# A change to a kernel

A Trainium2 kernel in raw Bass. Each change is traced through the code before it is run; then its result is given, and at the end why.

## The inputs

From the reference program:

~~~python
kernel_name = 'mk_conv_seq_d2_conv_nchw512_101b3e'
~~~

The reference program's inputs, by name, type and shape:

~~~text
x: float32 [8, 512, 32, 32]
L0_conv_gn_w: float32 [512]
L0_conv_gn_b: float32 [512]
L0_conv_qkv_w: float32 [1536, 512]
L0_conv_qkv_b: float32 [1536]
L0_conv_proj_w: float32 [512, 512]
L0_conv_proj_b: float32 [512]
L1_conv_wq: float32 [512, 512]
L1_conv_wk: float32 [512, 512]
L1_conv_wv: float32 [512, 512]
L1_conv_wo: float32 [512, 512]
L1_conv_ln_w: float32 [512]
L1_conv_ln_b: float32 [512]
~~~

## The kernel

This version passes the check below. Parts that the changes do not touch are left out, as marked.

~~~python
from contextlib import ExitStack
from dataclasses import dataclass
import numpy as np
import concourse.bass as bass
from concourse import mybir
ALU = mybir.AluOpType
ACT = mybir.ActivationFunctionType
F32 = mybir.dt.float32
F32R = mybir.dt.float32r
AX_X = mybir.AxisListType.X
P = 128
HALF = 512
BATCH, C, N = 8, 512, 1024
CT = C // P
NT = N // P
HEADS, HD = 8, 64
PAIRS = HEADS // 2
# ... lines 18 to 26 left out
ALL_HEADS, ALL_PAIRS = BATCH * HEADS, BATCH * PAIRS
STEPS = NT
TILES = ALL_HEADS * STEPS
# ... lines 30 to 40 left out
def parts_by_step():
    at = {}
    def put(h, s, u, parts=HALF_UNITS):
        at.setdefault((h, s), []).append((u, parts))
# ... lines 45 to 67 left out
    return at
PARTS = parts_by_step()
UNITS = {at: [u for u, parts in us if 1 in parts] for at, us in PARTS.items()}
UNIT_ORDER = PROLOGUE + [u for h in range(ALL_HEADS) for s in range(STEPS) for u in UNITS.get((h, s), [])] + EPILOGUE
# ... lines 72 to 76 left out
W_SLOTS = 2
# ... lines 78 to 84 left out
def max_tile(h, s):
    if s < AHEAD:
        return h, NT - AHEAD + s
    return (h + 1, s - AHEAD) if h + 1 < ALL_HEADS else None
# ... lines 89 to 92 left out
def bank_events():
    events, at, last = [], 0, {}
    def take(e, closed=None):
        if e not in last:
            events.append((e, closed))
        last[e] = at
    for u in PROLOGUE:
        at += 12
        take(u)
    for h in range(ALL_HEADS):
        for s in range(STEPS):
            block = max_tile(h, s)
            at += 7
            if block:
                take(("m", *block, 0), before(h, s))
            for u, parts in PARTS.get((h, s), []):
                at += {"g": 1, "vt": 2}.get(u[0], 6 * len(parts))
                take(u)
            at += 5
            if block:
                take(("m", *block, 1))
    for u in EPILOGUE:
        at += 12
        take(u)
    return events, last
def assign_banks():
    events, end = bank_events()
    until, holder, bank, had = [0] * BANKS, [None] * BANKS, {}, {}
    for e, closed in events:
        open_banks = [i for i in range(BANKS) if closed is None or holder[i] not in UNITS.get(closed, [])]
# ... lines 123 to 138 left out
def attention_layer(nc, x, w_pieces, bias_half, bias_v, bias_o, gn_wb, x1, consts):
# ... lines 140 to 147 left out
    xs = sb("x_tiles", [P, CT, N])
# ... lines 149 to 154 left out
    v1 = sb("v_high", [P, 2, NT, 3, HD], F32R)
    v2 = sb("v_low", [P, 2, NT, 3, HD], F32R)
# ... lines 157 to 164 left out
    mcol = sb("row_max", [P, 2, 2, NT])
    mtop = sb("row_max_top", [P, 2, NT], F32R)
# ... lines 167 to 173 left out
    dcol = sb("den_columns", [P, 2, NT])
    rcol = sb("rec_columns", [P, 2, NT])
# ... lines 176 to 180 left out
    raw2 = xs[:, :, :].rearrange("p c n -> p (c n)").rearrange("p (w m o) -> p w m o", w=2, m=CT)
# ... lines 182 to 220 left out
    def place(w):
# ... lines 222 to 227 left out
        return (xs[:, 2 * i, 0:HALF], xs[:, 2 * i, HALF:N].bitcast(F32R), xs[:, 2 * i + 1, 0:HALF].bitcast(F32R))
    def place_use(w):
        return (w, 1) if w < EARLY else (EARLY + (w - EARLY) % 2, (w - EARLY) // 2 + 1)
    def tensor(pe, then):
        mm = nc.tensor.matmul
        def max_count(h, i, n):
            return (h * NT + i) * 2 + n + 1
# ... lines 235 to 250 left out
        def project(u, parts):
# ... lines 252 to 254 left out
            slot = m % W_SLOTS
            high, low = (oh, ol) if u[0] == "o" else (hh, hl)
            if 0 in parts:
# ... lines 258 to 260 left out
                else:
                    pe.wait_ge(s_w[slot], 32 * (m // W_SLOTS))
# ... lines 263 to 267 left out
            for c in [2 * part + j for part in parts for j in range(2)]:
# ... lines 269 to 271 left out
                w1, w2 = wh[:, slot, c * P:(c + 1) * P], wl[:, slot, c * P:(c + 1) * P]
                mm(fill[:, :], w1, high[:, c, cols], start=(c == 0), stop=False)
                mm(fill[:, :], w1, low[:, c, cols], start=False, stop=False)
# ... lines 275 to 277 left out
        def turn_v(u):
# ... lines 279 to 281 left out
            for j in range(NT // 2):
# ... lines 283 to 323 left out
        def scores(h, s):
# ... lines 325 to 327 left out
            else:
                pe.wait_ge(s_mx, 2 * (NT - AHEAD))
# ... lines 330 to 366 left out
        def step(h, s):
# ... lines 368 to 374 left out
            for u, parts in PARTS.get((h, s), []):
# ... lines 376 to 391 left out
        for h in range(ALL_HEADS):
# ... lines 393 to 397 left out
        def last_output(t, out):
            m = PIECES.index(("o", BATCH - 1, t))
            slot = m % W_SLOTS
            pe.wait_ge(s_w[slot], 32 * (m // W_SLOTS))
            pe.wait_ge(s_ol, ALL_PAIRS)
            pe.wait_ge(s_oh, ALL_PAIRS)
            for i in range(2):
                cols = slice(i * HALF, (i + 1) * HALF)
                for c in range(CT):
                    w1, w2 = wh[:, slot, c * P:(c + 1) * P], wl[:, slot, c * P:(c + 1) * P]
# ... lines 408 to 411 left out
        then(pe, last_output)
    def scalar(act, then):
# ... lines 414 to 465 left out
        def normed_full(b, t):
            act.wait_ge(s_gab, b + 1)
            a, c = gs[:, 6, t:t + 1], gs[:, 7, t:t + 1]
            nc.scalar.activation(xs[:, t, :], xs[:, t, :], ACT.Identity, bias=c, scale=a).then_inc(s_h32, 1)
        def normed_high(b, t):
# ... lines 471 to 476 left out
            nc.scalar.activation(hh[:, t, :], xs[:, t, :], ACT.Copy).then_inc(s_hh, 1)
# ... lines 478 to 487 left out
        def step(h, s):
# ... lines 489 to 492 left out
            for u in UNITS.get((h, s), []):
# ... lines 494 to 505 left out
            if h == ALL_HEADS - 2:
# ... lines 507 to 517 left out
        for h in range(ALL_HEADS):
# ... lines 519 to 521 left out
        then(act, lambda: o_high(ALL_PAIRS - 1))
    def vector(dve, then):
        stt, tt = nc.vector.scalar_tensor_tensor, nc.vector.tensor_tensor
        def split_low(w):
            raw, high, low = place(w)
            dve.wait_ge(s_rawh, w + 1)
            tt(low, raw, high.bitcast(F32), ALU.subtract).then_inc(s_rawl, 1)
# ... lines 529 to 532 left out
        def normed_first(t):
            nc.vector.tensor_scalar(xs[:, t, :], xs[:, t, :], gs[:, 6, t:t + 1], gs[:, 7, t:t + 1], ALU.mult,
                                    ALU.add).then_inc(s_f32, 1)
        def reduce_max(h, i, n):
            m = (h * NT + i) * 2 + n
            dve.wait_ge(s_max, m + 1)
            nc.vector.reduce_max(mcol[:, h % 2, n, i:i + 1], max_bank(h, i, n)[:, :], AX_X).then_inc(s_mx, 1)
        def top_of_halves(h, i):
            blocks = slice(4 * i, 4 * i + 4)
            dve.wait_ge(s_mx, (h * NT + 4 * i + 4) * 2)
# ... lines 543 to 578 left out
        def last_residual(t, out):
            dve.wait_ge(s_unit, unit(("o", BATCH - 1, t, 1)))
            dve.wait_ge(s_xin[t], xin(("r", BATCH - 1)))
            stt(out=xs[:, t, :], in0=out, scalar=bo[:, t:t + 1], in1=xs[:, t, :],
                op0=ALU.add, op1=ALU.add).then_inc(s_x1, 2)
        def residual(u):
# ... lines 585 to 588 left out
            stt(out=xs[:, t, cols], in0=fill_of(u)[:, :], scalar=bo[:, t:t + 1], in1=xs[:, t, cols],
# ... lines 590 to 621 left out
        def tile_stats(b, t):
# ... lines 623 to 625 left out
            for i in range(2):
                nc.vector.bn_stats(bst[:, i, :], xs[:, t, i * HALF:(i + 1) * HALF]).then_inc(s_bn, 1)
# ... lines 628 to 630 left out
        def normed_low(b, t):
            dve.wait_ge(s_hh, bt((b, t)))
            tt(hl[:, t, :], xs[:, t, :], hh[:, t, :].bitcast(F32), ALU.subtract).then_inc(s_hl, 1)
# ... lines 634 to 641 left out
        def step(h, s):
# ... lines 643 to 655 left out
            if t > 0:
                for u in UNITS.get(behind, []):
# ... lines 658 to 673 left out
            if t - 1 >= (ALL_HEADS - 2) * STEPS and t - 1 < (ALL_HEADS - 1) * STEPS:
# ... lines 675 to 703 left out
        for h in range(ALL_HEADS):
# ... lines 705 to 707 left out
        reciprocal(ALL_HEADS - 1)
        then(dve, lambda: o_low(ALL_PAIRS - 1), last_residual)
    def gpsimd(pool, then):
        def normalise(h):
            a = h % 2
            rows = slice(a * HD, (a + 1) * HD)
# ... lines 714 to 717 left out
            nc.gpsimd.tensor_tensor(on[rows, :], nd[rows, a, :], on[rows, :], ALU.mult).then_inc(s_on, 1)
        def rstd(b):
            pool.wait_ge(s_gst, gst((b, "var")))
            if b > 0:
                pool.wait_ge(s_on, HEADS * (b - 1) + 4)
            nc.gpsimd.tensor_tensor(gs[:, 5, :], gs[:, 4, :], gs[:, 0, :], ALU.pow).then_inc(s_rstd, 1)
# ... lines 724 to 730 left out
        rstd(0)
        for h in range(1, ALL_HEADS):
            b = h // HEADS + 1
            if h % HEADS == 5 and b < BATCH:
                rstd(b)
            normalise(h - 1)
        normalise(ALL_HEADS - 1)
        then(pool)
    def sync(sp, early, then, raw4):
# ... lines 740 to 746 left out
        def store_split(w):
            _, high, low = place(w)
# ... lines 749 to 751 left out
            sp.dma_start(to[1], low.bitcast(F32)).then_inc(s_split[place_use(w)[0]], 16)
        def load_piece(m):
            slot = m % W_SLOTS
# ... lines 755 to 761 left out
            sp.dma_start(wh[:, slot, :].bitcast(F32), src[0]).then_inc(s_w[slot], 16)
            sp.dma_start(wl[:, slot, :].bitcast(F32), src[1]).then_inc(s_w[slot], 16)
# ... lines 764 to 788 left out
        def rec_to_rows(h):
            a = h % 2
            sp.wait_ge(s_rrow[a], 16 * (h // 2 + 1))
            if h > 1:
                sp.wait_ge(s_ol, h // 2)
            sp.dma_start(on[a * HD:(a + 1) * HD, :], rrow[a:a + 1, :].broadcast_to([HD, N])).then_inc(s_rb[a], 16)
        def load_x(b, t):
# ... lines 796 to 800 left out
            sp.dma_start(xs[:, t, :], x[b, t * P:(t + 1) * P, :]).then_inc(s_xin[t], 16)
        def load_residual(b, t):
            if b + 1 < BATCH:
                sp.wait_ge(s_hl, bt((b + 1, t)))
            else:
                sp.wait_ge(s_raw2l, 2 * CT)
            sp.dma_start(xs[:, t, :], x[b, t * P:(t + 1) * P, :]).then_inc(s_xin[t], 16)
        def store(b, t):
            sp.wait_ge(s_x1, oo(("o", b, t, 1)))
            sp.dma_start(x1[b, t * P:(t + 1) * P, :], xs[:, t, :]).then_inc(s_xout[t], 16)
# ... lines 811 to 813 left out
        def step(h, s):
            here = UNITS.get((h, s), [])
# ... lines 816 to 829 left out
            if h > 0:
# ... lines 831 to 834 left out
                if s == 5:
                    rec_to_rows(h - 1)
# ... lines 837 to 849 left out
            if h == ALL_HEADS - 2 and s == 1:
                early(sp)
            if h == ALL_HEADS - 3 and s == 0:
# ... lines 853 to 856 left out
            if h % HEADS == 6 and s == 2 and h // HEADS + 1 < BATCH:
                for t in range(CT):
                    load_residual(h // HEADS, t)
        for t in range(CT):
            load_x(0, t)
        sp.dma_start(bh[:, :], bias_half).then_inc(s_par, 16)
        sp.dma_start(bv, bias_v).then_inc(s_par, 16)
        sp.dma_start(bo, bias_o).then_inc(s_par, 16)
        sp.dma_start(par[:, 2:4, :], gn_wb).then_inc(s_par, 16)
        for w in range(EARLY):
            load_raw(w)
        for w in range(EARLY):
            store_split(w)
        for u in PROLOGUE:
            if u[0] in ("k", "q"):
                twins(u)
            if u[0] in ("v", "k", "q") and u[-1] == 1:
                load_piece(PIECES.index(piece_of(u)) + W_SLOTS)
            if u == ("q", 0, 1):
                load_raw(EARLY)
        max_to_row(0, 0)
        for h in range(ALL_HEADS):
# ... lines 879 to 888 stand in the diff
    FIRST.append(FirstLayer(
        ctx, dict(tensor=tensor, scalar=scalar, vector=vector, gpsimd=gpsimd, sync=sync),
        dict(tiles=tiles, wv_p=wv_p, wo_p=wo_p),
        dict(s_sc=s_sc, s_pl=s_pl, s_plu=s_plu, s_mx=s_mx, s_nd=s_nd, s_kql=s_kql, s_vl=s_vl, s_ol=s_ol,
             s_oh=s_oh, s_on=s_on, s_x1=s_x1, s_unit=s_unit, s_mrow=s_mrow, s_raw2l=s_raw2l, s_raw2h=s_raw2h,
             stored=tokens_before, residual_done=lambda t: oo(("o", BATCH - 1, t, 1)),
             units_read=(kq(("q", ALL_PAIRS - 1, 1)), vt(("vt", ALL_PAIRS - 1, 1))),
             turned=unit(("vt", ALL_PAIRS - 1, 1)))))
    places.close()
TOP = 256
RT = TOP // P
LN_EPS = 1e-5
TOP_SCALE = C ** -0.5
CLIP = 80.0
FINITE = 3.4028234663852886e38
def batch(b):
    return b if 0 <= b < BATCH else None
def batches_of(i):
    return [batch(b) for b in (i + 2, i + 1, i, i - 1)]
BF16, U32 = mybir.dt.bfloat16, mybir.dt.uint32
ROUNDS = range(-2, BATCH + 1)
def round_order(i):
# ... lines 911 to 924 stand in the diff
                 ("s", b), ("e", 0, c), ("e", 1, c), ("at", b), ("e", 2, c), ("u", b)]
    else:
        order = [("q", b), ("id", a), ("k", b), ("e", 3, before), ("qt", b), ("kt", b), ("x", 0, c), ("x", 1, c),
                 ("x", 2, c), ("x", 3, c), ("xs", a), ("s", b), ("e", 0, c), ("at", b), ("e", 1, c), ("u", b),
                 ("e", 2, c)]
    if i == BATCH:
        order.append(("e", 3, c))
    return [u for u in order if u[-1] is not None]
SPLIT1 = ("qt", "kt", "at", "xs")
UNITS1 = [u for i in ROUNDS for u in round_order(i)]
# ... lines 935 to 947 stand in the diff
    return slot, last
SLOT1, HOLDER1 = tile_slots()
def top_layer(nc, x1, y, raw4, ln_wb, shapes_only, ident):
    first = FIRST.pop()
    mem, told = first.shared, first.signals
    with first.ctx as ctx:
        def sb(name, shape, dt=F32):
            return ctx.enter_context(nc.sbuf_tensor(name, shape, dt))
        def sem(name):
            return ctx.enter_context(nc.semaphore(name))
        def flat(ap):
            return ap.rearrange("p a b -> p (a b)")
        def whole(ap):
            return ap.rearrange("p a b c -> p (a b c)")
        changed = [sb(f"x_changed{i}", [P, RT, C]) for i in range(2)]
        ys, xr = sb("y_tiles", [P, 2, N]), sb("x1_again", [P, 2, N])
        wq, wk = (sb(n, [P, 2, CT, C], F32R) for n in ("wq_parts", "wk_parts"))
        x1_tiles, ww = [], []
        for i in range(2):
            x1_tiles.append(sb(f"x1_full{i}", [P, 2, N]))
            ww.append(sb(f"w_part{i}", [P, CT, C], F32R))
        x1f = [x1_tiles[i][:, j, :] for i in range(2) for j in range(2)]
        sel, flags = sb("chosen", [P, NT, TOP], F32R), sb("flags", [P, N])
        xsp, lnb = sb("x_chosen_parts", [P, 2, CT, TOP], F32R), sb("ln_weight_bias", [P, 2, C])
        back, xrow = [], []
        for i in range(2):
            back.append(sb(f"x_back{i}", [P, NT // 2, C]))
# ... lines 975 to 986 left out
        xl = sb("x_low", [P, CT, N], F32R)
        ranks, lower = sb("rank_numbers", [P, TOP]), sb("lower_tokens", [P, P])
        equal = sb("equal_flags", [P, P])[:, :].bitcast(BF16).rearrange("p (i x) -> p i x", i=2)
        imp, impf = sb("importance", [P, 2, NT]), sb("importance_finite", [P, NT], U32)
        cnt, st = sb("counts", [P, 5, NT]), sb("ln_parts", [P, 2, 6])
        mv, rs, sm = sb("ln_mean_var", [P, RT, 2]), sb("ln_rstd", [P, 3, RT]), sb("softmax_small", [P, 4, RT])
        idf, idx, carry = sb("id_full", [P, RT]), sb("id_whole", [P, 3, RT], U32), sb("carry1", [P, 1])
        numb = sb("token_numbers", [P, NT], F32R)
# ... lines 995 to 1016 left out
        im = Count([(k, b) for b in ALL for k in ("probe", "zero", "guard")])
        cn = Count([(k, b) for b in ALL for k in [("c", t) for t in range(NT)] + ["s1", "s2"]])
# ... lines 1019 to 1021 left out
        sf = Count([(k, b) for b in ALL for k in ("scale", "probe", "zero", "guard", "clip", "max", "neg", "recip",
                                                   "norm0", "norm1")])
        def slot(u):
            return ring[:, SLOT1[u], :]
        def second_tensor(pe, last_output):
            mm, tr = nc.tensor.matmul, nc.tensor.transpose
            def free(u):
                w = HOLDER1[u]
                if w is None:
                    if SLOT1[u] < 2:
                        pe.wait_ge(told["s_pl"], TILES)
                    elif SLOT1[u] == 2:
                        pe.wait_ge(told["s_mx"], 2 * NT * ALL_HEADS)
                        pe.wait_ge(told["s_nd"], 2 * ALL_HEADS)
# ... lines 1036 to 1038 left out
                else:
                    b = w[-1]
                    if w[0] == "t":
                        pe.wait_ge(a_sq, NT * b + 2 * w[1] + 2)
# ... lines 1043 to 1046 left out
                    elif w[0] == "rows":
                        pe.wait_ge(d_cnt, cn((("c", NT - 1), b)))
                    elif w[0] == "id":
# ... lines 1050 to 1062 left out
                return slot(u)
            def to_tokens(u):
                _, i, b = u
                out = free(u)
# ... lines 1067 to 1074 left out
            def turn_back(u):
                _, c, b = u
                out = free(u)
                for n in range(NT):
                    if c == 0 and n % (NT // 2) == 0:
                        pe.wait_ge(s_back[n // (NT // 2)], 16 * (b + 1))
                    done = tr(out[:, n * P:(n + 1) * P], back[n // (NT // 2)][:, n % (NT // 2), c * P:(c + 1) * P],
                              ident[:, :])
                done.then_inc(s_unit, 1)
            def output(u):
                _, t, b = u
                out = free(u)
# ... lines 1087 to 1098 left out
            def spread_importance(u):
                out = free(u)
                pe.wait_ge(d_imp, im(("guard", u[1])))
                for t in range(NT):
                    done = tr(out[:, t * P:(t + 1) * P], imp[:, 1, t:t + 1].broadcast_to([P, P]), ident[:, :])
                done.then_inc(s_unit, 1)
            def chosen_numbers(u):
                out = free(u)
                pe.wait_ge(d_set, 4)
                pe.wait_ge(d_sel, u[1] + 1)
                for t in range(NT):
                    done = mm(out[:, 0:TOP], numb[:, t:t + 1].broadcast_to([P, P]), sel[:, t, :],
                              start=(t == 0), stop=(t == NT - 1))
                done.then_inc(s_unit, 1)
            def to_channels(u, src):
                out = free(u)
# ... lines 1115 to 1119 left out
            def product(u):
                out = free(u)
# ... lines 1122 to 1131 left out
            def project(u, w):
                out = free(u)
                pe.wait_ge(d_lo, lo(("xs", u[1])))
# ... lines 1135 to 1141 left out
            def top_scores(u):
                out = free(u)
                pe.wait_ge(d_lo, lo(("qt", u[1])))
                pe.wait_ge(d_lo, lo(("kt", u[1])))
# ... lines 1146 to 1151 left out
            def turn_weights(u):
                out = free(u)
# ... lines 1154 to 1159 left out
            def change(u):
                out = free(u)
                pe.wait_ge(a_row, u[1] + 1)
                pe.wait_ge(d_row, u[1] + 1)
                pe.wait_ge(d_lo, lo(("at", u[1])))
# ... lines 1165 to 1170 left out
            for i in ROUNDS:
                for u in round_order(i):
# ... lines 1173 to 1177 left out
                    elif kind == "rows":
                        spread_importance(u)
                    elif kind == "id":
# ... lines 1181 to 1183 left out
                    elif kind == "xs":
# ... lines 1185 to 1189 left out
                    elif kind == "o":
                        last_output(u[1], free(u))
# ... lines 1192 to 1199 left out
                    elif kind == "qt":
                        pe.wait_ge(d_ln, ln(("q", "b1", b)))
                        to_channels(u, qn)
                    elif kind == "kt":
# ... lines 1204 to 1207 left out
                    elif kind == "at":
# ... lines 1209 to 1211 left out
        def second_scalar(act, last_o_high):
            act_ = nc.scalar.activation
            high_of = dict(xs=flat(xsp[:, 0, :, :]), qt=flat(q_t[:, 0, :, :]), kt=flat(k_t[:, 0, :, :]),
                           at=flat(a_t[:, 0, :, :]))
            def tokens(u):
# ... lines 1217 to 1221 left out
                act_(tok[:, i % 2, :], slot(u), ACT.Copy).then_inc(a_tok, 1)
                for a in range(2):
                    if a == 0:
                        act.wait_ge(a_tok, m + 1)
                    if i == 0 and a == 0 and b > 0:
                        act.wait_ge(d_imp, im(("guard", b - 1)))
                    act_(slot(u)[:, a * C:(a + 1) * C], slot(u)[:, a * C:(a + 1) * C], ACT.Square,
                         accum_out=imp[:, 0, 2 * i + a:2 * i + a + 1]).then_inc(a_sq, 1)
            def turned_back(u):
# ... lines 1231 to 1234 left out
                act_(xh[:, c, :], slot(u), ACT.Copy).then_inc(a_xh, 1)
            def rows_high(b):
                for r in range(RT):
                    act.wait_ge(s_gath[r], 16 * (b + 1))
                if b > 0:
                    act.wait_ge(s_unit, unit(("u", b - 1)))
                act_(flat(xrow[0][:, :, :]), flat(xsel[:, :, :]), ACT.Copy).then_inc(a_row, 1)
            def weighed(u):
                b = u[1]
                act.wait_ge(s_unit, unit(u))
                if b > 1:
                    for r in range(RT):
                        act.wait_ge(s_scat[r], 16 * (b - 1))
                act_(flat(changed[b % 2][:, :, :]), slot(u), ACT.Copy).then_inc(a_z, 1)
            def high(u):
                to = high_of[u[0]]
                act.wait_ge(s_unit, unit(u))
                act_(to, slot(u)[:, 0:to.shape[1]], ACT.Copy).then_inc(a_hi, 1)
            def exps(b):
                act.wait_ge(d_sm, sf(("neg", b)))
                for r in range(RT):
                    act_(ex[:, r, :], sc[:, r, :], ACT.Exp, bias=sm[:, 0, r:r + 1],
                         accum_out=sm[:, 1, r:r + 1]).then_inc(a_ex, 1)
            def product_high(j):
                act.wait_ge(s_unit, unit(("w", j, 0)))
                act_(ww_row[0][:, j * N:(j + 1) * N], slot(("w", j, 0)), ACT.Copy).then_inc(a_w, 1)
            def weights_high(i):
# ... lines 1262 to 1278 stand in the diff
                        weighed(u)
                    elif u[0] == "s":
# ... lines 1281 to 1286 stand in the diff
                           qt=[flat(q_t[:, i, :, :]) for i in range(2)], kt=[flat(k_t[:, i, :, :]) for i in range(2)],
                           at=[flat(a_t[:, i, :, :]) for i in range(2)])
            def guard(b):
                dve.wait_ge(a_sq, NT * (b + 1))
                v.tensor_scalar(impf[:, :], imp[:, 0, :], 0.0, 0.0, ALU.mult, ALU.is_equal).then_inc(d_imp, 1)
                v.memset(imp[:, 1, :], 0.0).then_inc(d_imp, 1)
                dve.wait_ge(d_imp, im(("zero", b)))
                v.memset(carry[:, :], 0.0)
                v.copy_predicated(imp[:, 1, :], impf[:, :], imp[:, 0, :]).then_inc(d_imp, 1)
            def count(b, t):
                src = slot(("rows", b))
                if t == 0:
                    dve.wait_ge(s_unit, unit(("rows", b)))
                mine = imp[:, 1, t:t + 1]
                ones = junk[:, t % 2, :]
                if t > 1:
                    dve.wait_ge(d_cnt, cn((("c", t - 2), b)))
                if t > 0:
                    v.tensor_scalar(ones[:, 0:t * P], src[:, 0:t * P], mine, 0.0, ALU.is_ge, ALU.add,
                                    accum_out=cnt[:, 0, t:t + 1])
                v.tensor_scalar(ones[:, t * P:N], src[:, t * P:N], mine, 0.0, ALU.is_gt, ALU.add,
                                accum_out=cnt[:, 1, t:t + 1])
                v.scalar_tensor_tensor(out=equal[:, t % 2, :], in0=src[:, t * P:(t + 1) * P], scalar=mine,
                                       in1=lower[:, :], op0=ALU.is_equal, op1=ALU.mult,
                                       accum_out=cnt[:, 2, t:t + 1]).then_inc(d_cnt, 1)
            def choose(b):
                dve.wait_ge(d_cnt, cn((("c", NT - 1), b)))
                v.tensor_tensor(cnt[:, 3, :], cnt[:, 0, :], cnt[:, 1, :], ALU.add).then_inc(d_cnt, 1)
                dve.wait_ge(d_cnt, cn(("s1", b)))
                v.tensor_tensor(cnt[:, 4, :], cnt[:, 2, :], cnt[:, 3, :], ALU.add).then_inc(d_cnt, 1)
                dve.wait_ge(d_cnt, cn(("s2", b)))
                if b > 0:
                    dve.wait_ge(s_unit, unit(("id", b - 1)))
                for t in range(NT):
                    done = v.tensor_scalar(sel[:, t, :], ranks[:, :], cnt[:, 4, t:t + 1], None, ALU.is_equal)
                done.then_inc(d_sel, 1)
            def numbers(b):
                src = slot(("id", b))
                dve.wait_ge(s_unit, unit(("id", b)))
                for r in range(RT):
                    v.scalar_tensor_tensor(out=junk[:, r, 0:P], in0=src[:, r * P:(r + 1) * P], scalar=1.0,
                                           in1=ident[:, :], op0=ALU.mult, op1=ALU.mult,
                                           accum_out=idf[:, r:r + 1]).then_inc(d_id, 1)
                dve.wait_ge(d_id, ids((1, b)))
                if b > 2:
                    for r in range(RT):
                        dve.wait_ge(s_scat[r], 16 * (b - 2))
                v.tensor_copy(idx[:, b % 3, :], idf[:, :]).then_inc(d_id, 1)
            def rows_low(b):
                dve.wait_ge(a_row, b + 1)
                v.tensor_tensor(flat(xrow[1][:, :, :]), flat(xsel[:, :, :]), flat(xrow[0][:, :, :]).bitcast(F32),
                                ALU.subtract).then_inc(d_row, 1)
            def x_low(c, b):
                dve.wait_ge(a_xh, CT * b + c + 1)
                v.tensor_tensor(xl[:, c, :], slot(("x", c, b)), xh[:, c, :].bitcast(F32), ALU.subtract).then_inc(d_xl, 1)
            def y_tile(t, b):
                u, m = ("e", t, b), CT * b + t
                dve.wait_ge(s_unit, unit(u))
                dve.wait_ge(s_again[t % 2], 16 * (2 * b + t // 2 + 1))
                if m > 1:
                    dve.wait_ge(s_out[m % 2], 16 * (m // 2))
                else:
                    for c in range(CT):
                        dve.wait_ge(*told["stored"](BATCH - 1, c))
                v.tensor_tensor(ys[:, m % 2, :], slot(u), xr[:, t % 2, :], ALU.add).then_inc(d_y, 1)
            def low(u):
                to = part_of[u[0]]
                dve.wait_ge(a_hi, hi(u))
                v.tensor_tensor(to[1], slot(u)[:, 0:to[0].shape[1]], to[0].bitcast(F32), ALU.subtract
                                ).then_inc(d_lo, 1)
            def layer_norm(w, b):
                src, to = slot((w, b)), qn if w == "q" else kn
                dve.wait_ge(s_unit, unit((w, b)))
                for r in range(RT):
                    v.bn_stats(st[:, r, :], src[:, r * C:(r + 1) * C]).then_inc(d_ln, 1)
                    dve.wait_ge(d_ln, ln((w, f"s{r}", b)))
                    v.memset(carry[:, :], 0.0)
                    v.bn_aggr(mv[:, r, :], st[:, r, :]).then_inc(d_ln, 1)
                dve.wait_ge(d_ln, ln((w, "a1", b)))
                v.tensor_scalar(rs[:, 0, :], mv[:, :, 1], LN_EPS, None, ALU.add).then_inc(d_ln, 1)
                dve.wait_ge(p_pow, 2 * b + "qk".index(w) + 1)
                for r in range(RT):
                    v.scalar_tensor_tensor(out=to[:, r, :], in0=src[:, r * C:(r + 1) * C], scalar=mv[:, r, 0:1],
                                           in1=lnb[:, 0, :], op0=ALU.subtract, op1=ALU.mult).then_inc(d_ln, 1)
                    dve.wait_ge(d_ln, ln((w, f"w{r}", b)))
                    v.scalar_tensor_tensor(out=to[:, r, :], in0=to[:, r, :], scalar=rs[:, 1, r:r + 1],
                                           in1=lnb[:, 1, :], op0=ALU.mult, op1=ALU.add).then_inc(d_ln, 1)
            def softmax_in(b):
                src = slot(("s", b)).rearrange("p (r c) -> p r c", r=RT)[:, :, 0:TOP]
                step = lambda k: dve.wait_ge(d_sm, sf((k, b)))
                dve.wait_ge(s_unit, unit(("s", b)))
                v.tensor_scalar(ex[:, :, :], src, TOP_SCALE, None, ALU.mult).then_inc(d_sm, 1)
                step("scale")
                v.tensor_scalar(fin[:, :, :], ex[:, :, :], 0.0, 0.0, ALU.mult, ALU.is_equal).then_inc(d_sm, 1)
                v.memset(sc[:, :, :], 0.0).then_inc(d_sm, 1)
                step("zero")
                v.memset(carry[:, :], 0.0)
                v.copy_predicated(sc[:, :, :], fin[:, :, :], ex[:, :, :]).then_inc(d_sm, 1)
                step("guard")
                v.tensor_scalar(sc[:, :, :], sc[:, :, :], CLIP, -CLIP, ALU.min, ALU.max).then_inc(d_sm, 1)
                step("clip")
                v.reduce_max(sm[:, 3, :], sc[:, :, :], AX_X).then_inc(d_sm, 1)
                step("max")
                v.tensor_scalar(sm[:, 0, :], sm[:, 3, :], -1.0, None, ALU.mult).then_inc(d_sm, 1)
            def softmax_out(b):
                step = lambda k: dve.wait_ge(d_sm, sf((k, b)))
                dve.wait_ge(a_ex, RT * (b + 1))
                v.reciprocal(sm[:, 2, :], sm[:, 1, :]).then_inc(d_sm, 1)
                step("recip")
                for r in range(RT):
                    v.tensor_scalar(sc[:, r, :], ex[:, r, :], sm[:, 2, r:r + 1], None, ALU.mult).then_inc(d_sm, 1)
            for i in range(2):
                dve.wait_ge(told["s_mrow"][i], 16 * ALL_HEADS)
            v.memset(cnt[:, 0, 0:1], 0.0).then_inc(d_set, 1)
            v.memset(rs[:, 2, :], -0.5).then_inc(d_set, 1)
            dve.wait_ge(s_load_w, 16 * 2)
            v.tensor_scalar(flags[:, 0:P], lower[:, :], 1.0, 0.0, ALU.mult, ALU.add,
                            accum_out=idf[:, 0:1]).then_inc(d_set, 1)
            dve.wait_ge(d_set, 3)
            for t in range(NT):
                done = v.tensor_scalar(numb[:, t:t + 1], idf[:, 0:1], float(t * P), None, ALU.add)
            done.then_inc(d_set, 1)
            def product_low(j):
                src = slot(("w", j, 0))
                dve.wait_ge(s_unit, unit(("w", j, 0)))
                dve.wait_ge(a_w, j + 1)
                v.tensor_tensor(ww_row[1][:, j * N:(j + 1) * N], src, ww_row[0][:, j * N:(j + 1) * N].bitcast(F32),
                                ALU.subtract).then_inc(d_w, 1)
            product_low(0)
            guard(0)
            product_low(1)
            last_o_low()
# ... lines 1419 to 1458 stand in the diff
                    rows_low(b)
                if a is not None:
                    numbers(a)
                if b is not None:
                    layer_norm("k", b)
                if t is not None:
                    guard(t)
                if i > 1:
                    y_tile(3, c - 1)
                if b is not None:
                    low(("qt", b))
                    low(("kt", b))
                for n in range(CT):
                    x_low(n, c)
                if a is not None:
                    low(("xs", a))
                if b is not None:
                    softmax_in(b)
                if t is not None:
                    for n in range(2):
                        count(t, n)
                if b is not None:
                    softmax_out(b)
                y_tile(0, c)
                if t is not None:
                    for n in range(2, 4):
                        count(t, n)
                if b is not None:
                    low(("at", b))
                y_tile(1, c)
                if t is not None:
                    for n in range(4, NT):
                        count(t, n)
                y_tile(2, c)
                if t is not None:
                    choose(t)
            y_tile(3, BATCH - 1)
        def second_gpsimd(pool):
            def rstd(w, b):
                pool.wait_ge(d_ln, ln((w, "eps", b)))
                nc.gpsimd.tensor_tensor(rs[:, 1, :], rs[:, 0, :], rs[:, 2, :], ALU.pow).then_inc(p_pow, 1)
            def gather(b):
                pool.wait_ge(d_id, ids(("whole", b)))
                for j in range(2):
                    pool.wait_ge(s_tokd[j], 16 * 2 * (b + 1))
                if b > 0:
                    pool.wait_ge(s_unit, unit(("xs", b - 1)))
                    pool.wait_ge(d_row, b)
                else:
                    pool.wait_ge(told["s_oh"], ALL_PAIRS)
                    pool.wait_ge(told["s_ol"], ALL_PAIRS)
                for r in range(RT):
                    nc.gpsimd.indirect_dma_start(xsel[:, r, :], None, xtok[b % 4],
                                                 bass.IndirectOffsetOnAxis(idx[:, b % 3, r:r + 1], 0)
                                                 ).then_inc(s_gath[r], 16)
            def scatter(b):
                pool.wait_ge(a_z, b + 1)
                for r in range(RT):
                    pool.wait_ge(s_gath[r], 16 * (b + 1))
                for r in range(RT):
                    nc.gpsimd.indirect_dma_start(xtok[b % 4], bass.IndirectOffsetOnAxis(idx[:, b % 3, r:r + 1], 0),
                                                 changed[b % 2][:, r, :], None).then_inc(s_scat[r], 16)
            def weights_low(i):
                row = (wq_row, wk_row)[i]
                pool.wait_ge(a_wqk, i + 1)
                nc.gpsimd.tensor_tensor(row[:, CT * C:2 * CT * C], raw_row, row[:, 0:CT * C].bitcast(F32),
                                        ALU.subtract).then_inc(p_wqk, 1)
            pool.wait_ge(d_set, 2)
            weights_low(0)
            for i in ROUNDS:
                _, a, b, _ = batches_of(i)
                if i == -1:
# ... lines 1531 to 1540 stand in the diff
                    if a is not None:
                        gather(a)
                    scatter(b)
        def load(sp, b):
            for c in range(CT):
                if b > 0:
                    sp.wait_ge(s_unit, unit(("t", CT - 1, b - 1)))
                else:
                    sp.wait_ge(told["s_sc"], (ALL_HEADS - 2) * STEPS)
                sp.wait_ge(*told["stored"](b, c))
                sp.dma_start(x1f[c], x1[b, c * P:(c + 1) * P, :]).then_inc(s_in[c], 16)
        def second_sync_early(sp):
            load(sp, 0)
# ... lines 1554 to 1560 stand in the diff
                    sp.wait_ge(d_y, n - 1)
                else:
                    sp.wait_ge(*told["stored"](BATCH - 1, 2 + n))
                sp.dma_start(xr[:, c % 2, :], x1[b, c * P:(c + 1) * P, :]).then_inc(s_again[c % 2], 16)
            def load_back(b):
                for r in range(RT):
                    sp.wait_ge(s_scat[r], 16 * (b + 1))
                if b > 0:
                    sp.wait_ge(s_unit, unit(("x", CT - 1, b - 1)))
                for i in range(2):
                    sp.dma_start(back[i][:, :, :], xtok[b % 4][i * HALF:(i + 1) * HALF, :].rearrange(
                        "(n p) c -> p n c", p=P)).then_inc(s_back[i], 16)
            def store_tokens(b, i):
                sp.wait_ge(a_tok, CT * b + i + 1)
                if i == 0 and b > 3:
                    for j in range(2):
                        sp.wait_ge(s_back[j], 16 * (b - 3))
                sp.dma_start(xtok[b % 4][2 * i * P:(2 * i + 2) * P, :].rearrange("(a p) c -> p a c", p=P),
                             tok[:, i % 2, :].rearrange("p (a c) -> p a c", a=2)).then_inc(s_tokd[i % 2], 16)
            def store(b, t):
                m = CT * b + t
                sp.wait_ge(d_y, m + 1)
                sp.dma_start(y[b, t * P:(t + 1) * P, :], ys[:, m % 2, :]).then_inc(s_out[m % 2], 16)
            def load_weights(i):
                if i == 0:
                    sp.wait_ge(told["s_on"], ALL_HEADS)
                else:
# ... lines 1588 to 1615 stand in the diff
                if t is not None:
                    for n in range(CT):
                        store_tokens(t, n)
                if i > 1:
                    store(c - 1, 3)
                if c is not None:
                    load_again(c, 0)
                    load_again(c, 1)
                if t is not None and t + 1 < BATCH:
                    load(sp, t + 1)
                if c is not None:
                    store(c, 0)
                    load_again(c, 2)
                    store(c, 1)
                    load_again(c, 3)
                    store(c, 2)
            store(BATCH - 1, 3)
            for i in range(2):
                sp.wait_ge(s_out[i], 16 * 2 * BATCH)
        block = ctx.enter_context(nc.Block())
        @block.tensor
# ... lines 1637 to 1648 left out
        def _(sp):
            first.programs["sync"](sp, second_sync_early, second_sync, raw4)
# ... lines 1651 to 1676 left out
def kernel(**inputs):
# ... lines 1678 to 1682 left out
    order = np.arange(P)
    arrays = dict(
# ... lines 1685 to 1694 left out
        shapes=np.concatenate([np.tile(np.arange(TOP), (P, 1)), order[None, :] < order[:, None]],
# ... lines 1696 to 1708 left out
~~~

## The check

Each version is built for the chip and then run in the instruction-level simulator with its race detector on. The run must end, and the outputs must be finite and agree with the reference within bounds. A version can fail by a data race, a semaphore race, a deadlock, NaN or inf, wrong values, a read of memory that it has not written, or a refusal by the build. The simulator fills memory that was never written with NaN and refuses most reads of bytes that still belong to an earlier tile.

## Change 1, to the kernel above

~~~diff
--- before.py
+++ after.py
@@ -879,10 +879,8 @@
             for s in range(STEPS):
                 step(h, s)
         den_to_columns(ALL_HEADS - 1)
-        for t in range(CT):
-            load_residual(BATCH - 1, t)
         rec_to_row(ALL_HEADS - 1)
-        then(sp, lambda: rec_to_rows(ALL_HEADS - 1),
+        then(sp, lambda: rec_to_rows(ALL_HEADS - 1), lambda t: load_residual(BATCH - 1, t),
              lambda t: load_piece(PIECES.index(("o", BATCH - 1, t)) + W_SLOTS), lambda t: store(BATCH - 1, t))
     def tokens_before(b, c):
         return s_xout[c], xout(b)
@@ -911,14 +909,17 @@
     t, a, b, c = batches_of(i)
     before = batch(i - 2)
     if i == -2:
-        order = [("t", 0, t), ("t", 1, t), ("w", 0, t), ("t", 2, t), ("t", 3, t), ("w", 1, t), ("rows", t), ("o", 0, t),
-                 ("o", 1, t)]
+        order = [("t", 0, t), ("t", 1, t), ("w", 0, t), ("t", 2, t), ("t", 3, t), ("w", 1, t), ("rows", t),
+                 ("t", 0, t + 1), ("t", 1, t + 1), ("o", 0, t), ("t", 2, t + 1), ("t", 3, t + 1), ("o", 1, t)]
     elif i == -1:
-        order = [("t", 0, t), ("t", 1, t), ("id", a), ("t", 2, t), ("t", 3, t), ("o", 2, a), ("xs", a), ("rows", t),
-                 ("q", a), ("k", a), ("o", 3, a)]
+        order = [("id", a), ("rows", t), ("o", 2, a), ("t", 0, t + 1), ("t", 1, t + 1), ("xs", a), ("q", a), ("k", a),
+                 ("id", t), ("t", 2, t + 1), ("t", 3, t + 1), ("o", 3, a)]
     elif i == 0:
-        order = [("t", 0, t), ("t", 1, t), ("qt", b), ("kt", b), ("t", 2, t), ("t", 3, t), ("s", b), ("at", b), ("u", b),
-                 ("id", a), ("rows", t), ("xs", a)]
+        order = [("qt", b), ("kt", b), ("rows", t), ("xs", a), ("s", b), ("q", a), ("at", b), ("u", b)]
+    elif i == 1:
+        order = [("k", b), ("t", 0, t), ("t", 1, t), ("qt", b), ("kt", b), ("t", 2, t), ("t", 3, t), ("id", a),
+                 ("x", 0, c), ("x", 1, c), ("x", 2, c), ("x", 3, c), ("s", b), ("rows", t), ("e", 0, c), ("e", 1, c),
+                 ("xs", a), ("at", b), ("e", 2, c), ("u", b)]
     elif t is not None:
         order = [("q", b), ("t", 0, t), ("t", 1, t), ("id", a), ("k", b), ("t", 2, t), ("t", 3, t), ("e", 3, before),
                  ("qt", b), ("kt", b), ("x", 0, c), ("x", 1, c), ("rows", t), ("x", 2, c), ("x", 3, c), ("xs", a),
@@ -935,13 +936,14 @@
 SLOTS1 = 4
 TIME1 = dict(q=(5.4, 6), k=(5.4, 6), w=(5.4, 2.5), o=(5.4, 2), e=(5.4, 2.5), s=(2.9, 2), u=(2.6, 1.3), t=(0.9, 2.7), x=(0.9, 4),
              rows=(0.9, 32), id=(0.9, 6), qt=(0.9, 2.5), kt=(0.9, 2.5), xs=(0.9, 2.5), at=(0.4, 1.5))
+HELD1 = {("rows", 0): 11, ("rows", 1): 19, ("o", 0, 0): 9, ("o", 1, 0): 4, ("o", 3, 0): 7, ("id", 1): 4}
 def tile_slots():
     until, holder, slot, last, at, copied = [1, 2, 3, 0], [None] * SLOTS1, {}, {}, 0, 0
     for u in UNITS1:
         i = until.index(min(until))
         slot[u], last[u] = i, holder[i]
         at += TIME1[u[0]][0]
-        free = at + TIME1[u[0]][1]
+        free = at + HELD1.get(u, TIME1[u[0]][1])
         if u[0] == "t":
             copied = free = max(copied, at) + TIME1["t"][1]
         until[i], holder[i] = free, u
@@ -1262,17 +1264,17 @@
                 act.wait_ge(s_wr, 16 * (i + 1))
                 act_((wq_row, wk_row)[i][:, 0:CT * C], raw_row, ACT.Copy).then_inc(a_wqk, 1)
             for i in ROUNDS:
-                if 0 <= i < BATCH:
+                if 0 < i < BATCH:
                     rows_high(i)
                 for u in round_order(i):
                     if u[0] == "t":
                         tokens(u)
+                        if u[1:] in ((1, 1), (3, 1)):
+                            weights_high(u[1] // 2)
                     elif u[0] == "w":
                         product_high(u[1])
                         if u[1] == 1:
                             last_o_high()
-                            weights_high(0)
-                            weights_high(1)
                     elif u[0] == "x":
                         turned_back(u)
                     elif u[0] == "u":
@@ -1281,6 +1283,8 @@
                         exps(u[1])
                     elif u[0] in SPLIT1:
                         high(u)
+                        if u == ("xs", 0):
+                            rows_high(0)
         def second_vector(dve, last_o_low, last_residual):
             v = nc.vector
             part_of = dict(xs=[flat(xsp[:, i, :, :]) for i in range(2)],
@@ -1419,40 +1423,64 @@
             for t in range(NT):
                 count(0, t)
             choose(0)
+            guard(1)
             last_residual(0, slot(("o", 0, 0)))
+            numbers(0)
             last_residual(1, slot(("o", 1, 0)))
-            numbers(0)
-            guard(1)
-            last_residual(2, slot(("o", 2, 0)))
-            low(("xs", 0))
             for t in range(3):
                 count(1, t)
+            last_residual(2, slot(("o", 2, 0)))
+            for t in range(3, 6):
+                count(1, t)
+            low(("xs", 0))
+            for t in range(6, NT):
+                count(1, t)
+            rows_low(0)
             dve.wait_ge(s_lnb, 16 * 2)
             layer_norm("q", 0)
+            choose(1)
+            numbers(1)
             layer_norm("k", 0)
-            last_residual(3, slot(("o", 3, 0)))
+            guard(2)
             low(("qt", 0))
             low(("kt", 0))
-            rows_low(0)
-            for t in range(3, 5):
-                count(1, t)
+            low(("xs", 1))
+            last_residual(3, slot(("o", 3, 0)))
             softmax_in(0)
-            for t in range(5, 6):
-                count(1, t)
+            count(2, 0)
             softmax_out(0)
-            for t in range(6, NT):
-                count(1, t)
+            count(2, 1)
             low(("at", 0))
-            choose(1)
-            guard(2)
-            numbers(1)
-            for t in range(4):
+            layer_norm("q", 1)
+            rows_low(1)
+            for t in range(2, 4):
                 count(2, t)
-            low(("xs", 1))
-            for t in range(4, NT):
+            layer_norm("k", 1)
+            for t in range(4, 5):
+                count(2, t)
+            low(("qt", 1))
+            low(("kt", 1))
+            for t in range(5, NT):
                 count(2, t)
             choose(2)
-            for i in ROUNDS[3:]:
+            numbers(2)
+            for n in range(CT):
+                x_low(n, 0)
+            guard(3)
+            softmax_in(1)
+            count(3, 0)
+            softmax_out(1)
+            y_tile(0, 0)
+            low(("xs", 2))
+            for t in range(1, 4):
+                count(3, t)
+            low(("at", 1))
+            y_tile(1, 0)
+            for t in range(4, NT):
+                count(3, t)
+            y_tile(2, 0)
+            choose(3)
+            for i in ROUNDS[4:]:
                 t, a, b, c = batches_of(i)
                 if b is not None:
                     layer_norm("q", b)
@@ -1531,10 +1559,15 @@
                     gather(a)
                     weights_low(1)
                     rstd("q", a)
+                    gather(a + 1)
                     rstd("k", a)
                 elif i == 0:
+                    rstd("q", a)
                     scatter(b)
+                elif i == 1:
+                    rstd("k", b)
                     gather(a)
+                    scatter(b)
                 elif b is not None:
                     rstd("q", b)
                     rstd("k", b)
@@ -1554,7 +1587,7 @@
             sp.wait_ge(told["s_unit"], told["turned"])
             sp.dma_start(ranks[:, :], shapes_only[:, 0:TOP]).then_inc(s_load_w, 16)
             sp.dma_start(lower[:, :], shapes_only[:, TOP:TOP + P]).then_inc(s_load_w, 16)
-        def second_sync(sp, last_reciprocals, last_piece, last_store):
+        def second_sync(sp, last_reciprocals, last_load, last_piece, last_store):
             def load_again(b, c):
                 n = CT * b + c
                 if n > 1:
@@ -1588,28 +1621,35 @@
                     sp.wait_ge(p_wqk, 1)
                 sp.dma_start(raw_row, raw4[2 + i].rearrange("p m o -> p (m o)")).then_inc(s_wr, 16)
             store_tokens(0, 0)
+            last_reciprocals()
             store_tokens(0, 1)
-            last_reciprocals()
+            load(sp, 1)
+            store_tokens(0, 2)
             load_weights(0)
+            store_tokens(0, 3)
+            for t in range(CT):
+                last_load(t)
+            store_tokens(1, 0)
+            last_piece(0)
+            store_tokens(1, 1)
             sp.wait_ge(told["s_sc"], TILES)
             sp.dma_start(lnb[:, 0, :], ln_wb[0:1, :].broadcast_to([P, C])).then_inc(s_lnb, 16)
             sp.dma_start(lnb[:, 1, :], ln_wb[1:2, :].broadcast_to([P, C])).then_inc(s_lnb, 16)
-            store_tokens(0, 2)
-            store_tokens(0, 3)
-            load(sp, 1)
-            last_piece(0)
             load_weights(1)
-            last_piece(1)
-            store_tokens(1, 0)
-            store_tokens(1, 1)
-            for t in range(2):
-                last_store(t)
             store_tokens(1, 2)
             store_tokens(1, 3)
             load(sp, 2)
+            last_piece(1)
+            for t in range(2):
+                last_store(t)
+            store_tokens(2, 0)
             last_store(2)
+            store_tokens(2, 1)
+            store_tokens(2, 2)
+            store_tokens(2, 3)
+            load(sp, 3)
             last_store(3)
-            for i in ROUNDS[2:]:
+            for i in ROUNDS[3:]:
                 t, a, b, c = batches_of(i)
                 if c is not None:
                     load_back(c)
~~~

### Trace

1. Inventory, in diff order.
- First-layer sync: the four `load_residual(BATCH - 1, t)` calls become a callback (`xs`, `s_xin`).
- `round_order`: rounds -2 to 1 reordered; batch 1 tiles move to round -2, batch 2 to round -1, batch 3 stays in round 1.
- `HELD1`: changes `SLOT1`/`HOLDER1`, the PSUM ring.
- Scalar: `weights_high(0/1)` follow tokens (1,1) and (3,1); `rows_high(0)` follows high(xs,0).
- Vector: prologue rewritten through batch 3's `choose`; loop from `ROUNDS[4:]`.
- Pool: `gather(1)` between the two batch 0 `rstd`s; `rstd("q",1)` in round 0, `rstd("k",1)` in round 1.
- Sync: new parameter `last_load`, prologue rewritten, loop from `ROUNDS[3:]`.

2. Coverage. ROUNDS starts at -2, so `ROUNDS[4:]` starts at i=2 and `ROUNDS[3:]` at i=1. `batches_of`: i=-2 gives t=0; i=-1 t=1,a=0; i=0 t=2,a=1,b=0; i=1 t=3,a=2,b=1,c=0. Every unit appears once: k1 in round 1, q1 in round 0, id1 in -1, id2 in 1, id3 in 2, e(3,0) in round 2 through `before`. Vector has numbers 0, 1, 2, then numbers(3) at i=2. Sync stores tokens 0 to 2 and loads x1 batches 0 to 3 before round 1, which stores t=3 and loads 4. The callback order `reciprocals, load, piece, store` matches the new signature.

3. Do the counted semaphores keep their order? Split units in PE order: xs0, qt0, kt0, xs1, at0, qt1, kt1, xs2, at1. Vector `low` has exactly that order, and so does scalar through `round_order`. `cn`, `im` and `sf` are batch-major and the vector code runs them batch by batch. `p_pow` values 1 to 4 are q0, k0, q1, k1 on both sides. The Count tables for lo, hi, ln and unit are left out.

4. Ring slots, computed from `until = [1, 2, 3, 0]`. t00:3, t10:0, w0:1, t20:2, t30:3, w1:0, rows0:1, t01:2, t11:3, o0:0, t21:2, t31:3, o1:2. Round -1: id0:1 (after rows0), rows1:3 (t31), o2:0 (o0), t02:2 (o1), t12:1 (id0), xs0:0 (o2), q0:2 (t02), k0:0 (xs0), id1:1 (t12), t22:3 (rows1), t32:2 (q0), o3:3 (t22).
Round 0: qt0:1 (id1), kt0:0 (k0), rows2:2 (t32), xs1:1 (qt0), s0:0 (kt0), q1:1 (xs1), at0:3 (o3), u0:0 (s0).
Round 1: k1:3 (at0), t03:0 (u0), t13:1 (q1), qt1:0 (t03), kt1:0 (qt1), t23:3 (k1), t33:0 (kt1), id2:1 (t13), x0:3, x1:3 (x0), x2:0 (t33), x3:3 (x1), s1:1 (id2), rows3:0 (x2), e0:3 (x3), e1:2 (rows2), xs2:1 (s1), at1:3 (e0), e2:2 (e1), u1:3 (at1).

5. Deadlock in round -1? o2 needs residual 0; vector does it after `guard(1)`, which needs a_sq 16 from t31, already ahead on PE. t02 needs residual 1, behind numbers(0), which needs id0, ahead. xs0 needs residual 2, behind counts (1,0..2), which need rows1, ahead. t22 needs count (1,7), behind low(xs0), and xs0 precedes. t32 needs LN q0: `rows_low(0)` before it waits `a_row` 1, supplied by `rows_high(0)` right after high(xs0). No cycle there.

6. Does `gather(1)` before `rstd("k", 0)` close a loop? It waits for whole(1), 64 on both `s_tokd` semaphores, the xs0 unit and d_row 1. Vector runs rows_low(0), LN q0, choose(1), numbers(1), then LN k0. `rstd("q", 0)` precedes the gather, and id1 on PE sits behind k0 but does not need LN k0: its slot holder is t12. The order is feasible.

7. Round 0 and 1. Residual 3 sits behind low(xs1); xs1 needs slot 1 from qt0, lowered just before, while o3 is earlier on PE. at0 takes residual 3's bank, done before softmax_in(0). kt1 takes qt1's slot: vector lowers qt1 then kt1, with LN k1 before both and `rstd("k", 1)` behind scatter(0), whose u0 precedes k1. x1 and x3 reuse x0 and x1: `x_low` runs in order after numbers(2). `guard(3)` follows x_low(3) and needs only t33. at1 needs y_tile(0,0), placed before low(at1); e2 needs y_tile(1,0), after it. These meet.

8. Round 2 by the same rule: q2:1 (xs2), t04:2 (e2), t14:3 (u1), id3:2 (t04), k2:1 (q2), t34:0 (rows3), e3:2 (id3), x1:2 (e3), rows4:3 (qt2). Vector does LN q2, rows_low, numbers(3), LN k2, guard, y_tile(3,0), lows: compatible.

9. Sync. `load(sp, 1)` waits for t(3,0), which needs slot 3 from t00 only. Residual loads sit behind `load_weights(0)`, which waits `s_on`, fed by last_reciprocals already issued. weights_high(0) needs that load. weights_high(1) needs load_weights(1), behind last_piece(0), which has o0 as its apparent need (wait left out), and behind p_wqk 1. Scalar t21 and t31 use token halves stored by (1,0) and (1,1), both before load_weights(1). t22 needs store (2,0), behind last_store(1); t32 needs (2,1), behind last_store(2): residuals 0 to 2 all precede. load(3) waits for t(3,2). The tokens waits (lines 1217 to 1221) are left out.

10. Are buffers overwritten too soon? `xsel` by gather(1): PE xs0, and d_row 1, which implies a_row 1. `xsp` by xs1: after q0 and k0 on PE, and the Trainium skill states that matmuls complete in program order. `xrow`: rows_high(1) waits u0. `qn` by LN q1: after low(qt0). `sc` by softmax_in(1): after low(at0). `imp[:, 1]` by guard(2): after choose(1) waited for all counts, which waited for rows1. `imp[:, 0]`: t(0,b) waits guard(b-1). `idx` has three copies, and numbers(3) waits for scatter(0). `sel` by choose(b) waits id(b-1).

11. Semaphore race on `s_gath`? scatter(0) waits 16 after gather(1) was issued. The skill warns that two in-flight DMAs on one semaphore can fill each other's count. Here gather(1) starts only after d_row 1, behind rows_high(0)'s own wait for 16 on each; likewise gather(2) after d_row 2. Unambiguous.

12. Moving `load_residual` later keeps its `s_raw2l` wait; last_residual still waits `s_xin[t]`. Aliases of `raw_row`, `tok` and `junk` are left out; the printed waits on them are unchanged.

13. Weighing: no cycle, lost wait or miscount appears. The riskiest new access is gather(1) writing `xsel` early; `pool.wait_ge(d_row, b)` together with the xs wait closes it. Residual risk lies in hidden aliases and in hidden `free` branches. The forecast is a pass.

Verdict before the run: it passes the check (chance of passing: 85 in 100).

### Result

The version passed the check.

## Why change 1 passed

A near version deadlocked:

~~~text
DeadlockException: Deadlock detected!
simulate(): machine quiescent with 42 timeline(s) still parked — deadlock:
  core 0 I-13997: parked on SemWait { wait: SyncWait { sync_type: semaphore, id: 186, ant_name: Some("d_sel"), wait_mode: sem_ge_imm, wait_value: Some(2), wait_reg: None }, receive_overhead_ns: 29 }
  core 0 I-14016: p
~~~

From that version to this one:

~~~diff
--- before.py
+++ after.py
@@ -1265,5 +1265,5 @@
                 act_((wq_row, wk_row)[i][:, 0:CT * C], raw_row, ACT.Copy).then_inc(a_wqk, 1)
             for i in ROUNDS:
-                if 0 <= i < BATCH:
+                if 0 < i < BATCH:
                     rows_high(i)
                 for u in round_order(i):
@@ -1284,4 +1284,6 @@
                     elif u[0] in SPLIT1:
                         high(u)
+                        if u == ("xs", 0):
+                            rows_high(0)
         def second_vector(dve, last_o_low, last_residual):
             v = nc.vector
~~~

The easiest place to break is the batch 0 row copy. Vector runs `rows_low(0)`, which waits for `a_row` 1, before `layer_norm("q", 0)` and `choose(1)`. PE issues `("id", 1)` before `("t", 2, 2)` and `("t", 3, 2)`, and `chosen_numbers` waits there for `d_sel` 2, which `choose(1)` gives.

In the near version, `if 0 <= i < BATCH` put `rows_high(0)` at the start of round 0, so Scalar reached it only after `tokens` of those two tiles. Their units stand behind `("id", 1)` on PE. The cycle is `("id", 1)`, `choose(1)`, `rows_low(0)`, `rows_high(0)`, the two tiles, `("id", 1)`. The message's wait on `d_sel` with value 2 is that wait; the text is cut before the other partners, so they are likely rather than named.

This version closes it with `if u == ("xs", 0): rows_high(0)`. The `xs` unit precedes `("id", 1)` on PE, and `gather(0)` waits neither for `choose(1)` nor for later tiles. `if 0 < i < BATCH` keeps the copy from being issued twice. The rule comes from the code: each engine's program stops at an unmet wait, so the producer must not stand behind its consumer's successors. Nothing here was run on a chip.

The trace in hindsight. The forecast was right. Step 5 decided it: it ties `rows_low(0)` to `a_row` 1, "supplied by `rows_high(0)` right after high(xs0)". It follows another route, through t32 and the norm of q0. It does not spell out the route of the cycle above, in which `("id", 1)` needs `choose(1)`, behind the same `rows_low(0)`; step 6 lists that Vector order without drawing the link. The slots of steps 4 and 8 recount the same. Steps 3, 9 and 12 rested partly on left-out lines: the Count tables, the waits in `tokens` and `load_piece`, and the aliases. The pass settles those for the simulator only.

To carry over. When tile units of later batches are moved ahead on PE, check that each copy which Vector waits for before a `choose` is issued on Scalar ahead of the tiles that stand behind that `choose`'s consumer on PE.
